# Handing one more of the last batch tiles to the path where the Tensor engine transposes every gathered feature

A Trainium2 kernel in raw Bass, reviewed for correctness before it was run.

## The reference

~~~python
import numpy as np
import jax
import jax.numpy as jnp
def _softmax(x, axis=-1):
    return jax.nn.softmax(x, axis=axis)
def _gelu(x):
    return jax.nn.gelu(x, approximate=True)
def _silu(x):
    return jax.nn.silu(x)
def _sigmoid(x):
    return jax.nn.sigmoid(x)
def _layernorm(x, axis=-1, eps=1e-05):
    m = jnp.mean(x, axis=axis, keepdims=True)
    v = jnp.var(x, axis=axis, keepdims=True)
    return (x - m) / jnp.sqrt(v + eps)
def _scatter_add(tgt, idx, src, axis=0):
    return tgt.at[idx].add(src)
def _segment_sum(src, seg, n):
    return jax.ops.segment_sum(src, seg, n)
kernel_name = 'mk_dlrm_tower_d1_rec_r8_5cd529'
def setup_inputs(seed: int=0):
    np.random.seed(seed)
    _w = jnp.asarray
    def _rec_inputs():
        import jax
        import jax.numpy as jnp
        _tk = jax.random.key(seed)
        ids = jnp.stack([jax.random.randint(jax.random.fold_in(_tk, 200 + f), (2048,), 0, v, jnp.int32) for f, v in enumerate([12500, 1250, 1250, 12500, 125000, 1250, 1250, 12500, 12500, 12500, 1000, 12500, 12500, 1000, 1250, 12500, 1250, 1000, 1250, 1000, 1250, 1000, 1250, 1000, 1000, 1250])], axis=1)
        tbl_0 = 0.05 * jax.random.normal(jax.random.fold_in(_tk, 500 + 0), (12500, 128), jnp.float32)
        tbl_1 = 0.05 * jax.random.normal(jax.random.fold_in(_tk, 500 + 1), (1250, 128), jnp.float32)
        tbl_2 = 0.05 * jax.random.normal(jax.random.fold_in(_tk, 500 + 2), (1250, 128), jnp.float32)
        tbl_3 = 0.05 * jax.random.normal(jax.random.fold_in(_tk, 500 + 3), (12500, 128), jnp.float32)
        tbl_4 = 0.05 * jax.random.normal(jax.random.fold_in(_tk, 500 + 4), (125000, 128), jnp.float32)
        tbl_5 = 0.05 * jax.random.normal(jax.random.fold_in(_tk, 500 + 5), (1250, 128), jnp.float32)
        tbl_6 = 0.05 * jax.random.normal(jax.random.fold_in(_tk, 500 + 6), (1250, 128), jnp.float32)
        tbl_7 = 0.05 * jax.random.normal(jax.random.fold_in(_tk, 500 + 7), (12500, 128), jnp.float32)
        tbl_8 = 0.05 * jax.random.normal(jax.random.fold_in(_tk, 500 + 8), (12500, 128), jnp.float32)
        tbl_9 = 0.05 * jax.random.normal(jax.random.fold_in(_tk, 500 + 9), (12500, 128), jnp.float32)
        tbl_10 = 0.05 * jax.random.normal(jax.random.fold_in(_tk, 500 + 10), (1000, 128), jnp.float32)
        tbl_11 = 0.05 * jax.random.normal(jax.random.fold_in(_tk, 500 + 11), (12500, 128), jnp.float32)
        tbl_12 = 0.05 * jax.random.normal(jax.random.fold_in(_tk, 500 + 12), (12500, 128), jnp.float32)
        tbl_13 = 0.05 * jax.random.normal(jax.random.fold_in(_tk, 500 + 13), (1000, 128), jnp.float32)
        tbl_14 = 0.05 * jax.random.normal(jax.random.fold_in(_tk, 500 + 14), (1250, 128), jnp.float32)
        tbl_15 = 0.05 * jax.random.normal(jax.random.fold_in(_tk, 500 + 15), (12500, 128), jnp.float32)
        tbl_16 = 0.05 * jax.random.normal(jax.random.fold_in(_tk, 500 + 16), (1250, 128), jnp.float32)
        tbl_17 = 0.05 * jax.random.normal(jax.random.fold_in(_tk, 500 + 17), (1000, 128), jnp.float32)
        tbl_18 = 0.05 * jax.random.normal(jax.random.fold_in(_tk, 500 + 18), (1250, 128), jnp.float32)
        tbl_19 = 0.05 * jax.random.normal(jax.random.fold_in(_tk, 500 + 19), (1000, 128), jnp.float32)
        tbl_20 = 0.05 * jax.random.normal(jax.random.fold_in(_tk, 500 + 20), (1250, 128), jnp.float32)
        tbl_21 = 0.05 * jax.random.normal(jax.random.fold_in(_tk, 500 + 21), (1000, 128), jnp.float32)
        tbl_22 = 0.05 * jax.random.normal(jax.random.fold_in(_tk, 500 + 22), (1250, 128), jnp.float32)
        tbl_23 = 0.05 * jax.random.normal(jax.random.fold_in(_tk, 500 + 23), (1000, 128), jnp.float32)
        tbl_24 = 0.05 * jax.random.normal(jax.random.fold_in(_tk, 500 + 24), (1000, 128), jnp.float32)
        tbl_25 = 0.05 * jax.random.normal(jax.random.fold_in(_tk, 500 + 25), (1250, 128), jnp.float32)
        _rk = jax.random.fold_in(_tk, 7)
        r_dense_features = -0.000520686 + 1.00062 * jax.random.normal(jax.random.fold_in(_rk, 101), (2048, 128), jnp.float32)
        W_top1 = 0.0405887 * jax.random.normal(jax.random.fold_in(_tk, 801), (607, 512), jnp.float32)
        W_top2 = 0.0441942 * jax.random.normal(jax.random.fold_in(_tk, 802), (512, 256), jnp.float32)
        W_top3 = 0.0625 * jax.random.normal(jax.random.fold_in(_tk, 803), (256, 1), jnp.float32)
        b_top1 = jnp.zeros((512,), jnp.float32)
        b_top2 = jnp.zeros((256,), jnp.float32)
        return (r_dense_features, ids, tbl_0, tbl_1, tbl_2, tbl_3, tbl_4, tbl_5, tbl_6, tbl_7, tbl_8, tbl_9, tbl_10, tbl_11, tbl_12, tbl_13, tbl_14, tbl_15, tbl_16, tbl_17, tbl_18, tbl_19, tbl_20, tbl_21, tbl_22, tbl_23, tbl_24, tbl_25, W_top1, b_top1, W_top2, b_top2, W_top3)
    r_dense_features, ids, tbl_0, tbl_1, tbl_2, tbl_3, tbl_4, tbl_5, tbl_6, tbl_7, tbl_8, tbl_9, tbl_10, tbl_11, tbl_12, tbl_13, tbl_14, tbl_15, tbl_16, tbl_17, tbl_18, tbl_19, tbl_20, tbl_21, tbl_22, tbl_23, tbl_24, tbl_25, W_top1, b_top1, W_top2, b_top2, W_top3 = _rec_inputs()
    def _L0_rec_setup():
        import jax, jax.numpy as jnp
        import numpy as np
        F = 26
        key = jax.random.key(seed)
        k1, k2 = jax.random.split(key)
        B, D = (2048, 128)
        dense_features = jax.random.normal(k1, (B, D), dtype=jnp.float32)
        sparse_features = jax.random.normal(k2, (B, F, D), dtype=jnp.float32)
        return {'dense_features': dense_features, 'sparse_features': sparse_features}
    _L0_rec_all = _L0_rec_setup()
    _L0_rec_in = {k: v for k, v in _L0_rec_all.items() if k in ()}
    del _L0_rec_all
    return {'r_dense_features': r_dense_features, 'ids': ids, 'tbl_0': tbl_0, 'tbl_1': tbl_1, 'tbl_2': tbl_2, 'tbl_3': tbl_3, 'tbl_4': tbl_4, 'tbl_5': tbl_5, 'tbl_6': tbl_6, 'tbl_7': tbl_7, 'tbl_8': tbl_8, 'tbl_9': tbl_9, 'tbl_10': tbl_10, 'tbl_11': tbl_11, 'tbl_12': tbl_12, 'tbl_13': tbl_13, 'tbl_14': tbl_14, 'tbl_15': tbl_15, 'tbl_16': tbl_16, 'tbl_17': tbl_17, 'tbl_18': tbl_18, 'tbl_19': tbl_19, 'tbl_20': tbl_20, 'tbl_21': tbl_21, 'tbl_22': tbl_22, 'tbl_23': tbl_23, 'tbl_24': tbl_24, 'tbl_25': tbl_25, 'W_top1': W_top1, 'b_top1': b_top1, 'W_top2': W_top2, 'b_top2': b_top2, 'W_top3': W_top3}
def reference(r_dense_features, ids, tbl_0, tbl_1, tbl_2, tbl_3, tbl_4, tbl_5, tbl_6, tbl_7, tbl_8, tbl_9, tbl_10, tbl_11, tbl_12, tbl_13, tbl_14, tbl_15, tbl_16, tbl_17, tbl_18, tbl_19, tbl_20, tbl_21, tbl_22, tbl_23, tbl_24, tbl_25, W_top1, b_top1, W_top2, b_top2, W_top3):
    import jax
    import jax.numpy as jnp
    def _L0_rec_ref(dense_features, sparse_features):
        import jax, jax.numpy as jnp
        import numpy as np
        F = 26
        B, D = dense_features.shape
        combined = jnp.concatenate((dense_features[:, None, :], sparse_features), axis=1)
        interactions = jnp.einsum('bfd,bgd->bfg', combined, combined)
        iu, ju = jnp.triu_indices(F + 1, k=1)
        interactions_flat = interactions[:, iu, ju]
        return jnp.concatenate((dense_features, interactions_flat), axis=1)
    e = jnp.stack([tbl_0[ids[:, 0]], tbl_1[ids[:, 1]], tbl_2[ids[:, 2]], tbl_3[ids[:, 3]], tbl_4[ids[:, 4]], tbl_5[ids[:, 5]], tbl_6[ids[:, 6]], tbl_7[ids[:, 7]], tbl_8[ids[:, 8]], tbl_9[ids[:, 9]], tbl_10[ids[:, 10]], tbl_11[ids[:, 11]], tbl_12[ids[:, 12]], tbl_13[ids[:, 13]], tbl_14[ids[:, 14]], tbl_15[ids[:, 15]], tbl_16[ids[:, 16]], tbl_17[ids[:, 17]], tbl_18[ids[:, 18]], tbl_19[ids[:, 19]], tbl_20[ids[:, 20]], tbl_21[ids[:, 21]], tbl_22[ids[:, 22]], tbl_23[ids[:, 23]], tbl_24[ids[:, 24]], tbl_25[ids[:, 25]]], axis=1)
    z = _L0_rec_ref(r_dense_features, e)
    z = z.reshape(z.shape[0], -1)
    h = jnp.concatenate([z, r_dense_features], axis=1)
    h = jnp.maximum(h @ W_top1 + b_top1, 0.0)
    h = jnp.maximum(h @ W_top2 + b_top2, 0.0)
    y = h @ W_top3
    return y
_drawn_inputs = setup_inputs
def setup_inputs(seed=0):
    import zlib
    import numpy as np
    out = dict(_drawn_inputs(seed))
    spreads = {'b_top1': (0.0, 0.1), 'b_top2': (0.0, 0.1)}
    factors = {}
    for name, (base, spread) in spreads.items():
        noise = np.random.default_rng([zlib.crc32(name.encode()), seed]).standard_normal(out[name].shape)
        drawn = base * np.exp(spread * noise) if base else spread * noise
        out[name] = jnp.asarray(drawn.astype(out[name].dtype))
    for name, factor in factors.items():
        out[name] = (out[name] * factor).astype(out[name].dtype)
    return out
~~~

## The kernel before

This version passed the check below.

~~~python
import numpy as np
import concourse.bass as bass
from concourse import mybir
from contextlib import ExitStack
F32 = mybir.dt.float32
F32R = mybir.dt.float32r
I32 = mybir.dt.int32
ALU = mybir.AluOpType
ACT = mybir.ActivationFunctionType
P = 128
D = 128
BATCH = 2048
TILES = BATCH // P
JT = 4
BLOCKS = TILES // JT
BS = JT * P
N_TABLES = 26
SMALL = (10, 13, 17, 19, 21, 23, 24)
LARGE = tuple(f for f in range(N_TABLES) if f not in SMALL)
SMALL_ROWS = 1000
CH = 8
CP = SMALL_ROWS // CH
NS, NG = len(SMALL), len(LARGE)
FIXED = 1 + NS
SLOTS = FIXED + NG
ORDER = (0,) + tuple(1 + f for f in SMALL) + tuple(1 + f for f in LARGE)
W = 32
GS = 4
GROUPS = P // GS
BANK = 512
GB = 4
BUF_BANKS = 2
BUF_GROUPS = GB * BUF_BANKS
BUFS = GROUPS // BUF_GROUPS
PAIRS = SLOTS * (SLOTS - 1) // 2
DELTAS = PAIRS // SLOTS
XW = SLOTS + DELTAS
PC = 3
PR = PAIRS // PC
H1, H2 = 512, 256
N1, N2 = H1 // P, H2 // P
VT = 15
TB = 4
TURNS = [(i, min(TB, NG - i)) for i in range(VT, NG, TB)]
TURNS_ALL = [(i, min(TB, NG - i)) for i in range(0, NG, TB)]
NT = len(TURNS)
NT_ALL = len(TURNS_ALL)
LOOKS = max(NT - 1, 1)
BEFORE_PAIRS = 7
EVEN = (NS + 1) // 2
VC = 6
ODD = NS // 2
FIRST_ALL = 14
def turns_of(tile):
    return TURNS if tile < FIRST_ALL else TURNS_ALL
def uses(j):
    return j * (NT + 1)
def last_uses(t):
    return sum(len(turns_of(tile)) for tile in range(TILES - JT + 1, t + 1))
START_USES = EVEN + NT_ALL
BLOCK_USES = uses(JT)
LOOP_USES = START_USES + BLOCK_USES * (BLOCKS - 1)
def tower_program(nc, gather_ids, small_ids, dense_cols, dense_rows, small_tables, large_tables,
                  w_pairs, w_dense, w_dense2, w2, w3, b1, b2, y):
    ctx = ExitStack()
    with ctx:
        def sb(name, shape, dt=F32):
            return ctx.enter_context(nc.sbuf_tensor(name, shape, dt))
        def sem(name):
            return ctx.enter_context(nc.semaphore(name))
        rows = [sb(f"rows{i}", [P, NG, D]) for i in range(2)]
        feats = [sb(f"feats{i}", [P, P * W]) for i in range(2)]
        fixed = sb("fixed", [P, FIXED, 2 * BS])
        onehot = [sb(f"onehot{i}", [CP, CH, BS], F32R) for i in range(2)]
        table_hi = sb("table_hi", [CP, NS, CH * D], F32R)
        table_lo = sb("table_lo", [CP, NS, CH * D], F32R)
        wanted = [sb(f"wanted{i}", [CP, BS], I32) for i in range(2)]
        row_no_i = sb("row_no_i", [CP, CH], I32)
        row_no = sb("row_no", [CP, CH])
        minus_row_no = sb("minus_row_no", [CP, CH])
        one = sb("one", [CP, 1])
        ids = [sb(f"ids{i}", [P, NG], I32) for i in range(JT)]
        ident = sb("ident", [P, P])
        diag = sb("diag", [P, SLOTS * GROUPS])
        table = sb("table", [P, W * XW])
        pairs = sb("pairs", [P, PAIRS])
        pairs_t = sb("pairs_t", [PR, PC * P])
        dense = [sb(f"dense{i}", [P, P]) for i in range(JT)]
        w1_sb = sb("w1_sb", [P, (PC + 1) * H1])
        w2_sb = sb("w2_sb", [P, N1 * H2])
        w3_sb = sb("w3_sb", [P, N2])
        b1_sb = sb("b1_sb", [P, N1])
        b2_sb = sb("b2_sb", [P, N2])
        h1 = sb("h1", [P, N1 * P])
        h2 = sb("h2", [P, N2 * P])
        y_sb = sb("y_sb", [1, 2 * P])
        turn = [ctx.enter_context(nc.psum_tensor(f"turn{i}", [P, BANK], F32)) for i in range(2)]
        prod = [ctx.enter_context(nc.psum_tensor(f"prod{i}", [P, BUF_BANKS * BANK], F32)) for i in range(2)]
        mlp_a = ctx.enter_context(nc.psum_tensor("mlp_a", [P, BANK], F32))
        mlp_b = ctx.enter_context(nc.psum_tensor("mlp_b", [P, BANK], F32))
        ids_in = [sem(f"ids_in{i}") for i in range(JT)]
        gather_begun = sem("gather_begun")
        gathered_v = [sem(f"gathered_v{i}") for i in range(2)]
        gathered_t = [sem(f"gathered_t{i}") for i in range(2)]
        turned_v = sem("turned_v")
        wanted_in = [sem(f"wanted_in{i}") for i in range(2)]
        raw_in = [sem(f"raw_in{k}") for k in range(NS)]
        dense_cols_in = sem("dense_cols_in")
        dense_in = [sem(f"dense_in{i}") for i in range(JT)]
        w_dense_in = sem("w_dense_in")
        w_in = sem("w_in")
        w1_ready = sem("w1_ready")
        ident_zero = sem("ident_zero")
        ident_ready = sem("ident_ready")
        row_no_made = sem("row_no_made")
        row_no_ready = sem("row_no_ready")
        pads_ready = sem("pads_ready")
        hi_ready = sem("hi_ready")
        lo_ready = sem("lo_ready")
        onehot_begun = sem("onehot_begun")
        distance_made = sem("distance_made")
        onehot_rest_ready = sem("onehot_rest_ready")
        onehot_ready = sem("onehot_ready")
        turn_full = sem("turn_full")
        turn_read = sem("turn_read")
        look_full = sem("look_full")
        look_read = sem("look_read")
        fixed_placed = sem("fixed_placed")
        prod_full = sem("prod_full")
        prod_read = sem("prod_read")
        table_made = sem("table_made")
        table_wrapped = sem("table_wrapped")
        pairs_ready = sem("pairs_ready")
        pairs_turned = sem("pairs_turned")
        pairs_t_ready = sem("pairs_t_ready")
        l1_full = sem("l1_full")
        h1_ready = sem("h1_ready")
        l2_full = sem("l2_full")
        h2_ready = sem("h2_ready")
        l3_full = sem("l3_full")
        y_ready = sem("y_ready")
        y_stored = sem("y_stored")
        def feats_by_slot(i):
            return feats[i][:, :].rearrange("d (b w) -> d w b", w=W)
        block = ctx.enter_context(nc.Block())
        @block.sync
        def _(sp):
            def load_wanted(blk, k):
                v = NS * blk + k
                if not (isinstance(v, int) and v < 2):
                    sp.wait_ge(onehot_ready, v if k == 0 else v - 1)
                    made = v - 1 if k == 0 else v - 2
                    if isinstance(made, int) and 1 <= made < NS:
                        sp.wait_ge(onehot_rest_ready, made)
                sp.dma_start(wanted[k % 2][:, :], small_ids[bass.ds(blk, 1), k, :].broadcast_to([CP, BS]))\
                    .then_inc(wanted_in[k % 2], 16)
            def store_result(t, j):
                sp.wait_ge(y_ready, t + 1)
                sp.dma_start(y[bass.ds(t, 1), :], y_sb[:, (j % 2) * P:(j % 2 + 1) * P]).then_inc(y_stored, 16)
            def load_table(k):
                sp.dma_start(fixed[0:CP, 1 + k, :], small_tables[k].rearrange("(p c) d -> p (c d)", c=CH))\
                    .then_inc(raw_in[k], 16)
            load_wanted(0, 0)
            load_table(0)
            load_wanted(0, 1)
            load_table(1)
            sp.dma_start(ids[1][:, :], gather_ids[1]).then_inc(ids_in[1], 16)
            load_table(2)
            load_table(3)
            sp.dma_start(fixed[:, 0, 0:BS], dense_cols[0]).then_inc(dense_cols_in, 16)
            for k in range(2, NS):
                load_wanted(0, k)
                if k + 2 < NS:
                    load_table(k + 2)
                if k == 2:
                    for j in range(2, JT):
                        sp.dma_start(ids[j][:, :], gather_ids[j]).then_inc(ids_in[j], 16)
                if k == 3:
                    sp.dma_start(w1_sb[:, PC * H1:], w_dense).then_inc(w_dense_in, 16)
                    sp.dma_start(table[:, 0:H1], w_dense2).then_inc(w_dense_in, 16)
                if k == NS - 1:
                    sp.dma_start(w1_sb[0:PR, 0:PC * H1].rearrange("p (c n) -> p c n", c=PC),
                                 w_pairs.rearrange("c p n -> p c n")).then_inc(w_in, 16)
                    sp.dma_start(w2_sb[:, :].rearrange("p (c n) -> p c n", c=N1),
                                 w2.rearrange("(c p) n -> p c n", c=N1)).then_inc(w_in, 16)
                    sp.dma_start(w3_sb[:, :], w3).then_inc(w_in, 16)
                if k == 4:
                    sp.dma_start(b1_sb[:, :], b1).then_inc(w_in, 16)
                    sp.dma_start(b2_sb[:, :], b2).then_inc(w_in, 16)
                    for j in range(JT):
                        sp.dma_start(dense[j][:, :], dense_rows[j]).then_inc(dense_in[j], 16)
            load_wanted(1, 0)
            load_wanted(1, 1)
            def step_loads(b, j, more):
                if j < JT - 1:
                    for k in range(2 * j + 2, min(2 * j + 4, NS)):
                        load_wanted(b + 1, k)
                elif more:
                    load_wanted(b + 2, 0)
                    load_wanted(b + 2, 1)
                sp.wait_ge(l1_full, JT * b + j + 1)
                sp.dma_start(ids[j][:, :], gather_ids[bass.ds(JT * b + JT + j, 1)]
                             .rearrange("a p n -> (a p) n")).then_inc(ids_in[j], 16)
                sp.dma_start(dense[j][:, :], dense_rows[bass.ds(JT * b + JT + j, 1)]
                             .rearrange("a p n -> (a p) n")).then_inc(dense_in[j], 16)
                store_result(JT * b + j, j)
            def block_loads(b, more):
                sp.wait_ge(dense_cols_in, 16 * b + 16)
                sp.dma_start(fixed[:, 0, bass.ds(BS * ((b + 1) % 2), BS)], dense_cols[bass.ds(b + 1, 1)]
                             .rearrange("a p n -> (a p) n")).then_inc(dense_cols_in, 16)
                for j in range(JT):
                    step_loads(b, j, more)
            with sp.Fori(0, BLOCKS - 2) as b:
                block_loads(b, True)
            block_loads(BLOCKS - 2, False)
            for j in range(JT):
                store_result(JT * (BLOCKS - 1) + j, j)
            sp.wait_ge(y_stored, 16 * TILES)
        @block.gpsimd
        def _(gp):
            gp.iota(row_no_i[:, :], pattern=[[1, CH]], base=0, channel_multiplier=CH).then_inc(row_no_made, 1)
            gp.memset(ident[:, :], 0.0).then_inc(ident_zero, 1)
            def gather(j, ids_use):
                gp.wait_ge(ids_in[j], 16 * ids_use)
                gp.sem_inc(gather_begun, 1)
                for g in range(NG):
                    gp.indirect_dma_start(rows[j % 2][:, g, :], None, large_tables[g],
                                          bass.IndirectOffsetOnAxis(ap=ids[j][:, g:g + 1], axis=0))\
                        .then_inc((gathered_v if g < VT else gathered_t)[j % 2], 16)
            gather(0, 1)
            gp.wait_ge(ident_zero, 1)
            gp.affine_select(out=ident[:, :], in_=ident[:, :], compare_op=ALU.not_equal, fill=1.0,
                             base=0, pattern=[[-1, P]], channel_multiplier=1).then_inc(ident_ready, 1)
            gather(1, 1)
            def refill(b, i):
                gp.wait_ge(turn_full, START_USES + BLOCK_USES * b + (uses(i - 1) + NT if i else -1))
                gp.wait_ge(turned_v, JT * b + i + 1)
                gather((2 + i) % JT, b + 1 + (2 + i) // JT)
            with gp.Fori(0, BLOCKS - 1) as b:
                for i in range(JT):
                    refill(b, i)
            refill(BLOCKS - 1, 0)
            refill(BLOCKS - 1, 1)
        @block.scalar
        def _(act):
            def empty_features(i, banks, base, turns=TURNS):
                for n, (g, m) in enumerate(turns):
                    act.wait_ge(turn_full, base + n + 1)
                    nc.scalar.activation(feats_by_slot(i)[:, FIXED + g:FIXED + g + m, :],
                                         turn[(banks + n) % 2][:, 0:m * P].rearrange("d (f b) -> d f b", f=m),
                                         ACT.Copy).then_inc(turn_read, 1)
            def empty_even(k, half, bank, base):
                act.wait_ge(turn_full, base + 1)
                nc.scalar.activation(fixed[:, 1 + k, bass.ds(BS * half, BS)], turn[bank % 2][:, :], ACT.Copy)\
                    .then_inc(turn_read, 1)
            def empty_odd(k, half, full):
                act.wait_ge(look_full, full)
                nc.scalar.activation(fixed[:, 1 + k, bass.ds(BS * half, BS)], mlp_b[:, :], ACT.Copy)\
                    .then_inc(look_read, 1)
            def read_products(tile, i):
                act.wait_ge(prod_full, BUFS * tile + i + 1)
                for s in range(GS):
                    last = nc.scalar.activation(diag_part(diag, s, i), prod_part(prod[i % 2], s), ACT.Copy)
                last.then_inc(prod_read, 1)
            act.dma_start(ids[0][:, :], gather_ids[0]).then_inc(ids_in[0], 16)
            def empty_first(k):
                if k % 2:
                    empty_odd(k, 0, k // 2 + 1)
                elif k < NS - 1:
                    empty_even(k, 0, k // 2 + START_USES % 2, k // 2)
                else:
                    empty_even(k, 0, 1, START_USES - 1)
            def one_hot_rest(k):
                act.wait_ge(wanted_in[k % 2], 16 * (k // 2 + 1))
                for c in range(VC, CH):
                    nc.scalar.activation(onehot[k % 2][:, c, :], wanted[k % 2][:, :], ACT.Abs,
                                         bias=minus_row_no[:, c:c + 1]).then_inc(distance_made, 1)
                act.wait_ge(distance_made, k * (CH - VC))
                last = nc.scalar.activation(onehot[k % 2][:, VC:CH, :], onehot[k % 2][:, VC:CH, :].bitcast(F32),
                                            ACT.Relu, bias=one[:, :], scale=-1.0)
                last.then_inc(onehot_rest_ready, 1)
            act.wait_ge(row_no_ready, 3)
            nc.scalar.activation(y_sb[0:1, 0:1], one[0:1, :], ACT.Relu)
            def round_table(k):
                act.wait_ge(raw_in[k], 16)
                nc.scalar.activation(table_hi[:, k, :], fixed[0:CP, 1 + k, :], ACT.Copy).then_inc(hi_ready, 1)
            round_table(0)
            for k in range(NS):
                if k + 1 < NS:
                    round_table(k + 1)
                if k:
                    if k >= 2:
                        if k % 2:
                            act.wait_ge(look_full, k // 2)
                        else:
                            act.wait_ge(turn_full, k // 2)
                    one_hot_rest(k)
                if k:
                    empty_first(k - 1)
            act.wait_ge(pads_ready, 2)
            empty_features(0, EVEN - 1 + START_USES % 2, EVEN - 1, TURNS_ALL)
            empty_first(NS - 1)
            for i in range(BUFS):
                read_products(0, i)
            act.wait_ge(w_in, 5 * 16)
            def copy_pairs(t):
                act.wait_ge(pairs_turned, t + 1)
                nc.scalar.activation(pairs_t[:, :], mlp_a[0:PR, 0:PC * P], ACT.Copy).then_inc(pairs_t_ready, 1)
            def finish_first_layer(t):
                act.wait_ge(l1_full, t + 1)
                for n in range(N1):
                    last = nc.scalar.activation(h1[:, n * P:(n + 1) * P], mlp_b[:, n * P:(n + 1) * P], ACT.Relu,
                                                bias=b1_sb[:, n:n + 1])
                last.then_inc(h1_ready, 1)
            def finish_second_layer(t):
                act.wait_ge(l2_full, t + 1)
                for n in range(N2):
                    last = nc.scalar.activation(h2[:, n * P:(n + 1) * P], mlp_a[:, n * P:(n + 1) * P], ACT.Relu,
                                                bias=b2_sb[:, n:n + 1])
                last.then_inc(h2_ready, 1)
            def copy_result(t, j):
                act.wait_ge(l3_full, t + 1)
                if j:
                    act.wait_ge(y_stored, 16 * t)
                nc.scalar.activation(y_sb[:, (j % 2) * P:(j % 2 + 1) * P], mlp_b[0:1, 0:P],
                                     ACT.Copy).then_inc(y_ready, 1)
            def step(b, j):
                base = START_USES + BLOCK_USES * b + uses(j)
                bank = uses(j)
                t = JT * b + j
                empty_features((j + 1) % 2, bank, base)
                if j:
                    empty_odd(2 * j - 1, (b + 1) % 2, ODD * (b + 1) + j)
                copy_pairs(t)
                empty_even(2 * j, (b + 1) % 2, bank + NT, base + NT)
                finish_first_layer(t)
                read_products(t + 1, 0)
                read_products(t + 1, 1)
                finish_second_layer(t)
                read_products(t + 1, 2)
                copy_result(t, j)
                read_products(t + 1, 3)
            with act.Fori(0, BLOCKS - 1) as b:
                for j in range(JT):
                    step(b, j)
            for t in range(TILES - JT, TILES - 1):
                copy_pairs(t)
                empty_features((t + 1) % 2, last_uses(t), LOOP_USES + last_uses(t), turns_of(t + 1))
                finish_first_layer(t)
                for i in range(BUFS):
                    read_products(t + 1, i)
                finish_second_layer(t)
                copy_result(t, t % JT)
            copy_pairs(TILES - 1)
            finish_first_layer(TILES - 1)
            finish_second_layer(TILES - 1)
            copy_result(TILES - 1, JT - 1)
        @block.vector
        def _(dve):
            def one_hot(k, cs, use):
                if cs[0] == 0:
                    dve.wait_ge(wanted_in[k % 2], 16 * use)
                for c in cs:
                    made = nc.vector.tensor_scalar(onehot[k % 2][:, c, :], wanted[k % 2][:, :], row_no[:, c:c + 1],
                                                   None, ALU.is_equal)
                made.then_inc(onehot_begun if cs[-1] < VC - 1 else onehot_ready, 1)
            def place_fixed(i, j, half):
                nc.vector.tensor_copy(feats_by_slot(i)[:, 0:FIXED, :],
                                      fixed[:, :, bass.ds(BS * half + j * P, P)]).then_inc(fixed_placed, 1)
            def turn_rows(i, arrivals, quadrants=range(P // W)):
                dve.wait_ge(gathered_v[i], 16 * VT * arrivals)
                for qb in quadrants:
                    for qd in range(D // W):
                        last = nc.vector.transpose(
                            feats_by_slot(i)[W * qd:W * (qd + 1), FIXED:FIXED + VT, W * qb:W * (qb + 1)],
                            rows[i][W * qb:W * (qb + 1), 0:VT, W * qd:W * (qd + 1)])
                if quadrants[-1] == P // W - 1:
                    last.then_inc(turned_v, 1)
            def make_pairs(tile):
                dve.wait_ge(prod_read, BUFS * (tile + 1))
                nc.vector.transpose(table[:, :].rearrange("p (f g) -> p g f", g=XW)[:, 0:SLOTS, :],
                                    diag[:, :].rearrange("p (g n) -> p g n", n=GROUPS)).then_inc(table_made, 1)
                dve.wait_ge(table_made, tile + 1)
                rows_of = table[:, :].rearrange("p (f g) -> p f g", g=XW)[:, SLOTS - DELTAS:SLOTS, :]
                nc.vector.tensor_copy(rows_of[:, :, SLOTS:XW], rows_of[:, :, 0:DELTAS]).then_inc(table_wrapped, 1)
                dve.wait_ge(table_wrapped, tile + 1)
                if not (isinstance(tile, int) and tile == 0):
                    dve.wait_ge(pairs_turned, tile)
                nc.vector.tensor_copy(pairs[:, :].rearrange("p (f k) -> p f k", k=DELTAS),
                                      table[:, 1:1 + SLOTS * (XW + 1)]
                                      .rearrange("p (f g) -> p f g", g=XW + 1)[:, :, 0:DELTAS])\
                    .then_inc(pairs_ready, 1)
            nc.vector.memset(one[:, :], 1.0).then_inc(row_no_ready, 1)
            dve.wait_ge(row_no_made, 1)
            nc.vector.tensor_copy(row_no[:, :], row_no_i[:, :]).then_inc(row_no_ready, 1)
            nc.vector.tensor_scalar(minus_row_no[:, :], row_no_i[:, :], -1.0, None, ALU.mult).then_inc(row_no_ready, 1)
            for i in range(2):
                nc.vector.memset(feats[i][:, :].rearrange("d (b w) -> d b w", w=W)[:, :, SLOTS:W], 0.0)\
                    .then_inc(pads_ready, 1)
            dve.wait_ge(row_no_ready, 3)
            for k in range(NS):
                if k >= 2:
                    if k % 2:
                        dve.wait_ge(look_full, k // 2)
                    else:
                        dve.wait_ge(turn_full, k // 2)
                if k:
                    one_hot(k, range(VC), k // 2 + 1)
                else:
                    one_hot(0, range(CH // 2), 1)
                    one_hot(0, range(CH // 2, CH), 1)
                dve.wait_ge(hi_ready, k + 1)
                nc.vector.tensor_tensor(table_lo[:, k, :], fixed[0:CP, 1 + k, :],
                                        table_hi[:, k, :].bitcast(F32), ALU.subtract).then_inc(lo_ready, 1)
            dve.wait_ge(w_dense_in, 32)
            nc.vector.tensor_tensor(w1_sb[:, PC * H1:], w1_sb[:, PC * H1:], table[:, 0:H1], ALU.add)\
                .then_inc(w1_ready, 1)
            dve.wait_ge(turn_read, EVEN - 1)
            dve.wait_ge(look_read, ODD)
            dve.wait_ge(dense_cols_in, 16)
            nc.vector.tensor_copy(feats_by_slot(0)[:, 0:FIXED - 1, :], fixed[:, 0:FIXED - 1, 0:P])
            dve.wait_ge(turn_read, START_USES)
            nc.vector.tensor_copy(feats_by_slot(0)[:, FIXED - 1:FIXED, :], fixed[:, FIXED - 1:FIXED, 0:P])\
                .then_inc(fixed_placed, 1)
            dve.sem_inc(turned_v, 1)
            one_hot(0, range(CH), EVEN + 1)
            turn_rows(1, 1, range(2))
            make_pairs(0)
            turn_rows(1, 1, range(2, P // W))
            def step(b, j, look_up, more, turn_next):
                base = START_USES + BLOCK_USES * b
                t = JT * b + j
                even, odd = EVEN * (b + 1), ODD * (b + 1)
                if j < JT - 1:
                    place_fixed((j + 1) % 2, j + 1, b % 2)
                if look_up and j < JT - 1:
                    dve.wait_ge(look_full, odd + j)
                    one_hot(2 * j + 1, range(CH), odd + j + 1)
                    dve.wait_ge(turn_full, base + uses(j + 1))
                    one_hot(2 * j + 2, range(CH), even + j + 2)
                if j == JT - 1:
                    dve.wait_ge(turn_read, base + BLOCK_USES)
                    dve.wait_ge(look_read, ODD * (b + 2))
                    dve.wait_ge(dense_cols_in, 16 * (b + 2))
                    place_fixed((j + 1) % 2, 0, (b + 1) % 2)
                    if more:
                        one_hot(0, range(CH), even + EVEN + 1)
                if turn_next:
                    turn_rows(j % 2, 2 * b + j // 2 + 2, range(2))
                make_pairs(t + 1)
                if turn_next:
                    turn_rows(j % 2, 2 * b + j // 2 + 2, range(2, P // W))
            with dve.Fori(0, BLOCKS - 2) as b:
                for j in range(JT):
                    step(b, j, True, True, True)
            for j in range(JT):
                step(BLOCKS - 2, j, True, False, True)
            for j in range(JT - 1):
                step(BLOCKS - 1, j, False, False, TILES - JT + j + 2 < FIRST_ALL)
        @block.tensor
        def _(pe):
            def turn_bank(bank, filled):
                if not (isinstance(filled, int) and filled < 2):
                    pe.wait_ge(turn_read, filled - 1)
                return turn[bank % 2]
            def look_up_one(k, bank, c, part, first, final):
                return nc.tensor.matmul(bank[:, :], part[:, k, c * D:(c + 1) * D], onehot[k % 2][:, c, :],
                                        start=first, stop=final)
            def look_up_part(k, bank, chunks):
                last = None
                for c in chunks:
                    look_up_one(k, bank, c, table_hi, c == 0, False)
                    last = look_up_one(k, bank, c, table_lo, False, c == CH - 1)
                return last
            def look_up_first(k, bank):
                pe.wait_ge(hi_ready, k + 1)
                if k == 0:
                    pe.wait_ge(onehot_begun, 1)
                else:
                    pe.wait_ge(onehot_ready, k + 1)
                for c in range(CH):
                    if k == 0 and c == CH // 2:
                        pe.wait_ge(onehot_ready, 1)
                    if k and c == VC:
                        pe.wait_ge(onehot_rest_ready, k)
                    look_up_one(k, bank, c, table_hi, c == 0, False)
                pe.wait_ge(lo_ready, k + 1)
                for c in range(CH):
                    last = look_up_one(k, bank, c, table_lo, False, c == CH - 1)
                return last
            def turn_features(i, arrivals, bank, filled, turns=TURNS, odd=None, ready=0, tile=None):
                if turns[0][0] < VT:
                    pe.wait_ge(gathered_v[i], 16 * VT * arrivals)
                for n, (g, m) in enumerate(turns):
                    if g + m > VT >= g:
                        pe.wait_ge(gathered_t[i], 16 * (NG - VT) * arrivals)
                    to = turn_bank(bank + n, filled + n)
                    for f in range(m):
                        last = nc.tensor.transpose(to[:, f * P:(f + 1) * P], rows[i][:, g + f, :], ident[:, :])
                    last.then_inc(turn_full, 1)
                    if odd is not None and n < LOOKS:
                        if n == 0:
                            pe.wait_ge(y_ready, tile - 1)
                            pe.wait_ge(onehot_ready, ready)
                        looked = look_up_part(odd, mlp_b, range(CH * n // LOOKS, CH * (n + 1) // LOOKS))
                        if n == LOOKS - 1:
                            looked.then_inc(look_full, 1)
            def products(tile, parity, i):
                n = BUFS * tile + i
                if not (isinstance(n, int) and n < 2):
                    pe.wait_ge(prod_read, n - 1)
                x = feats[parity]
                for g in range(BUF_GROUPS):
                    own = x[:, (i * BUF_GROUPS + g) * P:(i * BUF_GROUPS + g + 1) * P]
                    at = (g // GB) * BANK + (g % GB) * GS * SLOTS
                    last = nc.tensor.matmul(prod[i % 2][:, at:at + GS * SLOTS], own,
                                            own.rearrange("d (s w) -> d s w", w=W)[:, :, 0:SLOTS],
                                            start=True, stop=True)
                last.then_inc(prod_full, 1)
            for k in range(NS):
                if k == NS - 1:
                    pe.wait_ge(ident_ready, 1)
                    turn_features(0, 1, EVEN - 1 + START_USES % 2, EVEN - 1, TURNS_ALL)
                if k % 2:
                    if k > 1:
                        pe.wait_ge(look_read, k // 2)
                    look_up_first(k, mlp_b).then_inc(look_full, 1)
                elif k < NS - 1:
                    look_up_first(k, turn_bank(k // 2 + START_USES % 2, k // 2)).then_inc(turn_full, 1)
                else:
                    look_up_first(k, turn_bank(1, START_USES - 1)).then_inc(turn_full, 1)
            pe.wait_ge(turn_read, START_USES)
            pe.wait_ge(fixed_placed, 1)
            for i in range(BUFS):
                products(0, 0, i)
            pe.wait_ge(w1_ready, 1)
            pe.wait_ge(w_in, 5 * 16)
            def turn_pairs(t):
                pe.wait_ge(pairs_ready, t + 1)
                for c in range(PC):
                    last = nc.tensor.transpose(mlp_a[0:PR, c * P:(c + 1) * P], pairs[:, c * PR:(c + 1) * PR],
                                               ident[:, :])
                last.then_inc(pairs_turned, 1)
            def first_layer(b, j):
                t = JT * b + j
                pe.wait_ge(pairs_t_ready, t + 1)
                pe.wait_ge(dense_in[j], 16 * (b + 1))
                if not (isinstance(t, int) and t == 0):
                    pe.wait_ge(y_ready, t)
                for n in range(N1):
                    for c in range(PC):
                        nc.tensor.matmul(mlp_b[:, n * P:(n + 1) * P], w1_sb[0:PR, c * H1 + n * P:c * H1 + (n + 1) * P],
                                         pairs_t[:, c * P:(c + 1) * P], start=(c == 0), stop=False)
                    last = nc.tensor.matmul(mlp_b[:, n * P:(n + 1) * P],
                                            w1_sb[:, PC * H1 + n * P:PC * H1 + (n + 1) * P],
                                            dense[j][:, :], start=False, stop=True)
                last.then_inc(l1_full, 1)
            def second_layer(t):
                pe.wait_ge(h1_ready, t + 1)
                for n in range(N2):
                    for c in range(N1):
                        last = nc.tensor.matmul(mlp_a[:, n * P:(n + 1) * P],
                                                w2_sb[:, c * H2 + n * P:c * H2 + (n + 1) * P],
                                                h1[:, c * P:(c + 1) * P], start=(c == 0), stop=(c == N1 - 1))
                last.then_inc(l2_full, 1)
            def third_layer(t):
                pe.wait_ge(h2_ready, t + 1)
                for c in range(N2):
                    last = nc.tensor.matmul(mlp_b[0:1, 0:P], w3_sb[:, c:c + 1],
                                            h2[:, c * P:(c + 1) * P], start=(c == 0), stop=(c == N2 - 1))
                last.then_inc(l3_full, 1)
            def step(b, j):
                base = START_USES + BLOCK_USES * b + uses(j)
                bank = uses(j)
                t = JT * b + j
                turn_features((j + 1) % 2, 2 * b + (j + 1) // 2 + 1, bank, base, TURNS,
                              2 * j - 1 if j else None, NS * (b + 1) + 2 * j, t + 1)
                even = turn_bank(bank + NT, base + NT)
                pe.wait_ge(onehot_ready, NS * (b + 1) + 2 * j + 1)
                before = 0 if j else BEFORE_PAIRS
                look_up_part(2 * j, even, range(before))
                turn_pairs(t)
                look_up_part(2 * j, even, range(before, CH)).then_inc(turn_full, 1)
                if j:
                    pe.wait_ge(look_read, ODD * (b + 1) + j)
                first_layer(b, j)
                wait_for_features(t + 1, base + NT)
                products(t + 1, (j + 1) % 2, 0)
                products(t + 1, (j + 1) % 2, 1)
                second_layer(t)
                products(t + 1, (j + 1) % 2, 2)
                third_layer(t)
                products(t + 1, (j + 1) % 2, 3)
            def wait_for_features(t, turns):
                pe.wait_ge(turn_read, turns)
                pe.wait_ge(fixed_placed, t + 1)
                if not (isinstance(t, int) and t >= FIRST_ALL):
                    pe.wait_ge(turned_v, t + 1)
            with pe.Fori(0, BLOCKS - 1) as b:
                for j in range(JT):
                    step(b, j)
            for t in range(TILES - JT, TILES - 1):
                turn_pairs(t)
                turn_features((t + 1) % 2, (t + 1) // 2 + 1, last_uses(t), LOOP_USES + last_uses(t), turns_of(t + 1))
                first_layer(t // JT, t % JT)
                wait_for_features(t + 1, LOOP_USES + last_uses(t + 1))
                for i in range(BUFS):
                    products(t + 1, (t + 1) % 2, i)
                second_layer(t)
                third_layer(t)
            turn_pairs(TILES - 1)
            first_layer(BLOCKS - 1, JT - 1)
            second_layer(TILES - 1)
            third_layer(TILES - 1)
def prod_part(buf, s):
    return buf[W * s:W * (s + 1), :].rearrange("p (k r) -> p k r", k=BUF_BANKS)[:, :, 0:GB * GS * SLOTS]\
        .rearrange("p k (g r) -> p k g r", g=GB)[:, :, :, s * SLOTS:(s + 1) * SLOTS]
def diag_part(diag, s, i):
    return diag[W * s:W * (s + 1), :].rearrange("p (f n) -> p n f", n=GROUPS)[
        :, i * BUF_GROUPS:(i + 1) * BUF_GROUPS, :].rearrange("p (k g) f -> p k g f", k=BUF_BANKS)
def kernel(**inputs):
    import concourse.bacc as bacc
    from concourse import mybir as _mybir
    from concourse.bass_utils import run_bass_kernel_spmd
    arr = {k: np.ascontiguousarray(v) for k, v in inputs.items()}
    ids, x, w1 = arr["ids"], arr["r_dense_features"], arr["W_top1"]
    by_column = ids.reshape(TILES, GS, GROUPS, N_TABLES).transpose(0, 2, 1, 3).reshape(TILES, P, N_TABLES)
    x_column = x.reshape(TILES, GS, GROUPS, D).transpose(0, 2, 1, 3).reshape(BLOCKS, BS, D)
    first = np.arange(SLOTS).repeat(DELTAS)
    second = (first + np.tile(np.arange(1, DELTAS + 1), SLOTS)) % SLOTS
    a, c = np.array(ORDER)[first], np.array(ORDER)[second]
    lo, hi = np.minimum(a, c), np.maximum(a, c)
    pair_row = D + lo * SLOTS - lo * (lo + 1) // 2 + hi - lo - 1
    feeds = {
        "gather_ids": by_column[:, :, list(LARGE)],
        "small_ids": by_column.reshape(BLOCKS, BS, N_TABLES)[:, :, list(SMALL)].transpose(0, 2, 1),
        "dense_cols": x_column.transpose(0, 2, 1),
        "dense_rows": x.reshape(TILES, P, D).transpose(0, 2, 1),
        **{f"tbl_{f}": arr[f"tbl_{f}"] for f in range(N_TABLES)},
        "w_pairs": w1[pair_row].reshape(PC, PR, H1),
        "w_dense": w1[:D],
        "w_dense2": w1[D + PAIRS:],
        "w2": arr["W_top2"],
        "w3": arr["W_top3"].reshape(N2, P).T,
        "b1": arr["b_top1"].reshape(N1, P).T,
        "b2": arr["b_top2"].reshape(N2, P).T,
    }
    feeds = {f"in_{k}": np.ascontiguousarray(v) for k, v in feeds.items()}
    nc = bacc.Bacc("TRN2", target_bir_lowering=False, num_devices=1)
    ap = {k: nc.dram_tensor(k, v.shape, _mybir.dt.from_np(v.dtype), kind="ExternalInput").ap()
          for k, v in feeds.items()}
    y = nc.dram_tensor("out_y", (TILES, P), F32, kind="ExternalOutput").ap()
    tower_program(nc, ap["in_gather_ids"], ap["in_small_ids"], ap["in_dense_cols"], ap["in_dense_rows"],
                  [ap[f"in_tbl_{f}"] for f in SMALL], [ap[f"in_tbl_{f}"] for f in LARGE],
                  ap["in_w_pairs"], ap["in_w_dense"], ap["in_w_dense2"], ap["in_w2"], ap["in_w3"],
                  ap["in_b1"], ap["in_b2"], y)
    r = run_bass_kernel_spmd(nc, [feeds], core_ids=[0])
    return r.results[0]["out_y"].reshape(BATCH, 1)
~~~

## The change

The last tiles have no table look-ups for a following block, so the Tensor engine has time to spare there. Lowering `FIRST_ALL` from 14 to 13 makes tile 13 use `TURNS_ALL`: all 19 gathered tables are transposed on the Tensor engine in five banks and copied out by the Scalar engine, as already happens for tiles 14 and 15. The bank and semaphore arithmetic follows through `turns_of` and `last_uses`, and the wait on the Vector engine's transposes drops away for that tile.

~~~diff
--- before.py
+++ after.py
@@ -49,9 +49,9 @@
 BEFORE_PAIRS = 7
 EVEN = (NS + 1) // 2
 VC = 6
 ODD = NS // 2
-FIRST_ALL = 14
+FIRST_ALL = 13
 def turns_of(tile):
     return TURNS if tile < FIRST_ALL else TURNS_ALL
 def uses(j):
     return j * (NT + 1)
~~~

## The check

The check is the build for the chip, then a run in the instruction-level simulator with its race detector on. The run must end, and the outputs must be finite and agree with the reference within bounds. The ways it can end:

A. it passes
B. a data race: two accesses to the same memory (SBUF, PSUM or DRAM) that nothing orders, a PSUM bank conflict among them
C. a semaphore race: a wait that different increments can meet, or an increment or clear that is not ordered with a wait and can change what the wait sees
D. deadlock or hang: instructions wait on each other for ever, whether the build finds the cycle, the simulator stops, or the run times out
E. NaN or inf turns up in an output or on the way
F. wrong values: finite, but they differ from the reference by more than the check allows
G. a read of memory that was never written or still holds another tile's data, or an access out of bounds
H. the build refuses the kernel: no space, an operand or instruction that the hardware rules do not allow, or a check of the builder such as low-precision accumulation
I. the chip stops the program with an error

## The review, before the run

The constants come first. `TURNS` is `[(15, 4)]`, so NT = 1. `TURNS_ALL` has five entries, so NT_ALL = 5. START_USES = 9, BLOCK_USES = 8 and LOOP_USES = 33. `last_uses(12..15)` was 0, 1, 6, 11 and is now 0, 5, 10, 15.

**Turn banks and counts (safe).** For tile 13 the Tensor engine and the Scalar engine both start at bank 0 and base 33, for five uses. Tile 14 starts at bank 5 and base 38. Bank parity is continuous, `turn_bank` waits `filled - 1`, and `wait_for_features(13, 38)` matches the 38 increments of `turn_read`.

**`feats[1]`, slots 8 to 22 (doubtful).** The Vector engine is meant to stop turning tile 13, but the code that turns it does not consult `FIRST_ALL`.
- Step (b, j) turns tile 4b+j+2. Tile 13 therefore belongs to b = 2, j = 3, which is `step(BLOCKS - 2, j, True, False, True)` with a literal True.
- The only use of the constant on that engine is `TILES - JT + j + 2 < FIRST_ALL`. It tests 14, 15 and 16, and it was already False for all three.
- So the Vector engine still runs `turn_rows(1, 7, ...)` for tile 13, while the Scalar engine now also writes slots `FIXED + g` for g = 0..18.

For ordering, that step runs quadrants 0 and 1, then `make_pairs(12)`, then quadrants 2 and 3. `pairs_ready` reaches 13 before the second half. The Tensor engine passes `turn_pairs(12)` on that value and enters `turn_features(1, 7, 0, 33, TURNS_ALL)`. The Scalar engine waits only for `pairs_turned` and `turn_full` before it writes slots 8..11 over all 128 columns.

Nothing on that path waits for `turned_v` to reach 14. The eight remaining Vector transposes write columns 64..127 of the same slots, unordered with the Scalar copies. Both writers store the same values, but it is still an unordered write against a write. The Trainium skill's Architecture page says engines run in parallel and synchronise only through semaphores. In the version before, the Scalar engine wrote only slots 23..26 here, which were disjoint.

**`rows[1]` (doubtful).** `refill(BLOCKS - 1, 1)` gathers tile 15 over tile 13's rows.
- Its wait is `START_USES + BLOCK_USES * b + uses(0) + NT` = 33 + 1 = 34, plus `turned_v` >= 14.
- The value 34 was the only Tensor turn of tile 13. Now it is the first of five, and the last is 38.
- The `turned_v` wait is met because the Vector engine still turns tile 13. It orders the Vector engine's reads but not the Tensor engine's.
- The gathers into `rows[1][:, 4.., :]` are therefore unordered with the transposes of turns 1 to 4, which still read those rows.

**`gathered_t[1]` (doubtful, later).** Tile 13 waits for 16·4·7 = 448 at its fourth turn, (12, 4). The tile 15 gather may be issued after the first turn, so its increments are not ordered with that wait. These increments come from tables g >= 15, after the gathers that already conflict on `rows[1]`. The gather also waits for the Vector engine's second half, so the `feats[1]` conflict comes earlier.

**`turned_v` dropped from `wait_for_features(13, ...)`.** `fixed_placed` >= 14 comes from `place_fixed` in step (3, 0), after `turn_rows` in the Vector queue. The products are still ordered after those writes.

**Progress (safe).** `turn_full` reaches 34 and `turned_v` reaches 14, so the gathers issue. The `gathered_v[1]` wait of 16·15·7 matches tiles 1, 3, ..., 13. No wait exceeds its supply.

**Build, initialisation, numerics (safe).** No shape, dtype or allocation changes. Pads are cleared and all slots written. The fp32 transposes are the same kind that tiles 14 and 15 already used.

The least trusted place is tile 13's double ownership: the literal True in `step(BLOCKS - 2, ...)` against `turns_of(13)`. The refill threshold of 34 comes next.

A 3%, B 88%, C 5%, D 1%, E 0%, F 2%, G 1%, H 0%, I 0%.
Forecast: B

## The result

The version failed with a data race.

~~~text
RaceCondition: Single-core race (core 0)
WRITE(feats1) without proper synchronization with prior op WRITE(feats1) which is DVE instruction #479, but this WRITE is only synchronized with DVE instructions through #478.
Prior Instruction I-1937 : DVE StreamTranspose wait:S[gathered_v1]>=1680 out=[dt.float32@feats1_set+2056:[[4096, 32], [1, 15], [32, 32]]] in=[dt.float32@rows1_set+155648:[[2432, 32], [128, 15], [1, 32]]] 
Current Instruction I-1228 : ACT Activation wait:S[turn_full]>=34 out=[dt.float32@feats1_set+8:[[4096, 128], [1, 4], [32, 128]]] in=[dt.float32@turn0_set:[[512, 128], [1, 512]], 0, 1, 0] func=ActivationFunctionType.Copy  update:S[turn_read]++1
~~~

## The repair

A later version passed the same check. Against the failing version:

~~~diff
--- before.py
+++ after.py
@@ -38,6 +38,8 @@
 PC = 3
 PR = PAIRS // PC
 H1, H2 = 512, 256
+SECOND_AFTER = (1, 1, 1, 3)
+THIRD_AFTER = (2, 2, 2, 3)
 N1, N2 = H1 // P, H2 // P
 VT = 15
 TB = 4
@@ -50,7 +52,7 @@
 EVEN = (NS + 1) // 2
 VC = 6
 ODD = NS // 2
-FIRST_ALL = 13
+FIRST_ALL = TILES - 1
 def turns_of(tile):
     return TURNS if tile < FIRST_ALL else TURNS_ALL
 def uses(j):
@@ -138,8 +140,14 @@
         l2_full = sem("l2_full")
         h2_ready = sem("h2_ready")
         l3_full = sem("l3_full")
+        tail_l1_full = sem("tail_l1_full")
+        tail_h1_ready = sem("tail_h1_ready")
+        tail_l2_full = sem("tail_l2_full")
+        tail_h2_ready = sem("tail_h2_ready")
         y_ready = sem("y_ready")
         y_stored = sem("y_stored")
+        def tail_bank(n):
+            return prod[n // BUF_BANKS][:, (n % BUF_BANKS) * BANK:(n % BUF_BANKS) * BANK + P]
         def feats_by_slot(i):
             return feats[i][:, :].rearrange("d (b w) -> d w b", w=W)
         block = ctx.enter_context(nc.Block())
@@ -318,11 +326,11 @@
                     last = nc.scalar.activation(h2[:, n * P:(n + 1) * P], mlp_a[:, n * P:(n + 1) * P], ACT.Relu,
                                                 bias=b2_sb[:, n:n + 1])
                 last.then_inc(h2_ready, 1)
-            def copy_result(t, j):
+            def copy_result(t, j, bank=mlp_b):
                 act.wait_ge(l3_full, t + 1)
                 if j:
                     act.wait_ge(y_stored, 16 * t)
-                nc.scalar.activation(y_sb[:, (j % 2) * P:(j % 2 + 1) * P], mlp_b[0:1, 0:P],
+                nc.scalar.activation(y_sb[:, (j % 2) * P:(j % 2 + 1) * P], bank[0:1, 0:P],
                                      ACT.Copy).then_inc(y_ready, 1)
             def step(b, j):
                 base = START_USES + BLOCK_USES * b + uses(j)
@@ -334,12 +342,12 @@
                 copy_pairs(t)
                 empty_even(2 * j, (b + 1) % 2, bank + NT, base + NT)
                 finish_first_layer(t)
-                read_products(t + 1, 0)
-                read_products(t + 1, 1)
-                finish_second_layer(t)
-                read_products(t + 1, 2)
-                copy_result(t, j)
-                read_products(t + 1, 3)
+                for i in range(BUFS):
+                    read_products(t + 1, i)
+                    if i == SECOND_AFTER[j]:
+                        finish_second_layer(t)
+                    if i == THIRD_AFTER[j]:
+                        copy_result(t, j)
             with act.Fori(0, BLOCKS - 1) as b:
                 for j in range(JT):
                     step(b, j)
@@ -350,10 +358,18 @@
                 for i in range(BUFS):
                     read_products(t + 1, i)
                 finish_second_layer(t)
-                copy_result(t, t % JT)
+                if t < TILES - 2:
+                    copy_result(t, t % JT)
             copy_pairs(TILES - 1)
-            finish_first_layer(TILES - 1)
-            finish_second_layer(TILES - 1)
+            copy_result(TILES - 2, JT - 2, turn[0])
+            for n in range(N1):
+                act.wait_ge(tail_l1_full, n + 1)
+                nc.scalar.activation(h1[:, n * P:(n + 1) * P], tail_bank(n), ACT.Relu, bias=b1_sb[:, n:n + 1])\
+                    .then_inc(tail_h1_ready, 1)
+            for n in range(N2):
+                act.wait_ge(tail_l2_full, n + 1)
+                nc.scalar.activation(h2[:, n * P:(n + 1) * P], turn[n][:, 0:P], ACT.Relu, bias=b2_sb[:, n:n + 1])\
+                    .then_inc(tail_h2_ready, 1)
             copy_result(TILES - 1, JT - 1)
         @block.vector
         def _(dve):
@@ -563,10 +579,10 @@
                                                 w2_sb[:, c * H2 + n * P:c * H2 + (n + 1) * P],
                                                 h1[:, c * P:(c + 1) * P], start=(c == 0), stop=(c == N1 - 1))
                 last.then_inc(l2_full, 1)
-            def third_layer(t):
+            def third_layer(t, bank=mlp_b):
                 pe.wait_ge(h2_ready, t + 1)
                 for c in range(N2):
-                    last = nc.tensor.matmul(mlp_b[0:1, 0:P], w3_sb[:, c:c + 1],
+                    last = nc.tensor.matmul(bank[0:1, 0:P], w3_sb[:, c:c + 1],
                                             h2[:, c * P:(c + 1) * P], start=(c == 0), stop=(c == N2 - 1))
                 last.then_inc(l3_full, 1)
             def step(b, j):
@@ -585,12 +601,12 @@
                     pe.wait_ge(look_read, ODD * (b + 1) + j)
                 first_layer(b, j)
                 wait_for_features(t + 1, base + NT)
-                products(t + 1, (j + 1) % 2, 0)
-                products(t + 1, (j + 1) % 2, 1)
-                second_layer(t)
-                products(t + 1, (j + 1) % 2, 2)
-                third_layer(t)
-                products(t + 1, (j + 1) % 2, 3)
+                for i in range(BUFS):
+                    products(t + 1, (j + 1) % 2, i)
+                    if i == SECOND_AFTER[j]:
+                        second_layer(t)
+                    if i == THIRD_AFTER[j]:
+                        third_layer(t)
             def wait_for_features(t, turns):
                 pe.wait_ge(turn_read, turns)
                 pe.wait_ge(fixed_placed, t + 1)
@@ -607,11 +623,34 @@
                 for i in range(BUFS):
                     products(t + 1, (t + 1) % 2, i)
                 second_layer(t)
-                third_layer(t)
+                if t < TILES - 2:
+                    third_layer(t)
+            pe.wait_ge(dense_in[JT - 1], 16 * BLOCKS)
+            pe.wait_ge(prod_read, BUFS * TILES)
+            for n in range(N1):
+                nc.tensor.matmul(tail_bank(n), w1_sb[:, PC * H1 + n * P:PC * H1 + (n + 1) * P], dense[JT - 1][:, :],
+                                 start=True, stop=False)
+            pe.wait_ge(h2_ready, TILES - 1)
             turn_pairs(TILES - 1)
-            first_layer(BLOCKS - 1, JT - 1)
-            second_layer(TILES - 1)
-            third_layer(TILES - 1)
+            third_layer(TILES - 2, turn[0])
+            pe.wait_ge(pairs_t_ready, TILES)
+            for n in range(N1):
+                for c in range(PC):
+                    last = nc.tensor.matmul(tail_bank(n), w1_sb[0:PR, c * H1 + n * P:c * H1 + (n + 1) * P],
+                                            pairs_t[:, c * P:(c + 1) * P], start=False, stop=(c == PC - 1))
+                last.then_inc(tail_l1_full, 1)
+            pe.wait_ge(y_ready, TILES - 1)
+            for n in range(N2):
+                for c in range(N1):
+                    pe.wait_ge(tail_h1_ready, c + 1)
+                    last = nc.tensor.matmul(turn[n][:, 0:P], w2_sb[:, c * H2 + n * P:c * H2 + (n + 1) * P],
+                                            h1[:, c * P:(c + 1) * P], start=(c == 0), stop=(c == N1 - 1))
+                last.then_inc(tail_l2_full, 1)
+            for c in range(N2):
+                pe.wait_ge(tail_h2_ready, c + 1)
+                last = nc.tensor.matmul(mlp_b[0:1, 0:P], w3_sb[:, c:c + 1], h2[:, c * P:(c + 1) * P],
+                                        start=(c == 0), stop=(c == N2 - 1))
+            last.then_inc(l3_full, 1)
 def prod_part(buf, s):
     return buf[W * s:W * (s + 1), :].rearrange("p (k r) -> p k r", k=BUF_BANKS)[:, :, 0:GB * GS * SLOTS]\
         .rearrange("p k (g r) -> p k g r", g=GB)[:, :, :, s * SLOTS:(s + 1) * SLOTS]
~~~

## Which parts matter

Each of these was run through the same check:

- only the part of the repair at lines 41 to 41 (from `N1, N2 = H1 // P, H2 // P`) of the failing version: failed with a data race, as before
- only the part of the repair at lines 53 to 143 (from `FIRST_ALL = 13`) of the failing version: passed the check
- only the part of the repair at lines 321 to 325 (from `def copy_result(t, j):`) of the failing version: failed with a data race, as before

## Why

`FIRST_ALL` is read in three places: `turns_of(tile)`, the skip of the `turned_v` wait in `wait_for_features`, and one argument of the Vector engine's last loop. With 13, `turns_of(13)` becomes `TURNS_ALL`. The Tensor engine now transposes all 19 gathered features of tile 13, and the Scalar engine copies them to slots 8 to 26 of `feats[1]`.

The Vector engine's work on tile 13 is not governed by the constant. `step(b, j)` turns tile 4b + j + 2, so tile 13 belongs to b = 2, j = 3. That trip comes from `step(BLOCKS - 2, j, True, False, True)`, whose last argument is a literal. The test `TILES - JT + j + 2 < FIRST_ALL` covers only 14, 15 and 16, and it is False for all three with 14 and with 13. Slots 8 to 22 of tile 13 therefore have two writers.

The message can be counted out.
- The Vector wait `gathered_v1>=1680` is 16·15·7, the seventh arrival in `rows[1]`, which is tile 13.
- Its output offset 2056 is 64·32 + 8, so column 64, slot 8. Its input offset 155648 is 64·2432, so partition 64. This is the first transpose of `turn_rows(..., range(2, P // W))`, the second half.
- The Scalar copy waits for `turn_full>=34`, which is base 33 plus one, the first of tile 13's five turns. It writes slots 8 to 11 over all 128 columns.

In Vector code order, the first half comes first, then `make_pairs(12)`, then the second half. `make_pairs(12)` raises `pairs_ready` to 13. That releases `turn_pairs(12)`, then `turn_features(1, 7, 0, 33, TURNS_ALL)`, then the Scalar copy. This chain orders the copy after the pair copy of `make_pairs(12)` and no further. That fits the tool's words "only synchronized with DVE instructions through #478", with #479 the next instruction.

In the version with 14, the Scalar engine wrote only slots 23 to 26 of tile 13. These are disjoint from the Vector engine's slots.

The repair line that matters is `FIRST_ALL = TILES - 1`, which is 15. Tile 13 returns to `TURNS`, so slots 8 to 22 have the Vector engine as sole writer. Tile 14 also goes back: the test gives 14 < 15, the Vector engine turns it, and `wait_for_features(14, ...)` again waits for `turned_v`. Apart from tile 0, whose calls name `TURNS_ALL` directly, tile 15 alone uses it.

The part at lines 53 to 143 passed on its own. Besides this line it adds only the tail semaphores and `tail_bank`, which nothing uses when that part stands alone. The parts at line 41 and at lines 321 to 325 left the race. The reordered layers, the tail banks and the new last-tile sequence have nothing to do with it. This is a cure, because the second writer is gone. It gives up the aim of moving tile 13 to the Tensor engine. Going back to 14 is the other value shown to pass.

Keeping tile 13 on `TURNS_ALL` would need more (not run). One way is for the literal to become a test against `FIRST_ALL`. The last refill's wait for `turned_v` at 14 must then be replaced, since the counter would stop at 13. Its `turn_full` threshold must rise from 34 to 38.

That threshold points at a second hazard, which the tool did not reach. `refill(BLOCKS - 1, 1)` gathers tile 15 into `rows[1]` once `turn_full` is 34 and `turned_v` is 14. In the failing version, the Tensor engine's turns 35 to 38 still read tile 13's rows there. By the code nothing orders the two; no run isolates it. The same holds for the `gathered_t[1]` wait at the fourth turn.

## On a chip

The reported pair alone would do little harm on a chip, because both engines write the same transposed values of the same rows. The early refill of `rows[1]` could put tile 15's rows into tile 13's features and give wrong results. This rests on the code and on the Trainium skill's Architecture page, which says engines are ordered only by semaphores; no chip run is shown.

## The review in hindsight

The review was right, on the buffer and the pair of instructions the tool named. The deciding step was to map `step(b, j)` to tile 4b + j + 2 and find that tile 13 falls under "a literal True", while the test on `FIRST_ALL` "was already False for all three". It then followed `pairs_ready` to 13 and saw that it releases the Scalar copy before the Vector engine's second half. It also said why the version before was safe: slots 23 to 26 were disjoint.

There is one small flaw. "Both writers store the same values" is stated for the whole conflict. The review's next section shows that turns 1 to 4 (counted from 0) may read rows already overwritten by the gather of tile 15, so the statement is secure only for the first turn. This did not affect the forecast.

## What to carry to other kernels

When a constant moves a piece of work from one engine to another, list every place that decides who does that work, including literal arguments in unrolled calls that the constant never reaches. Then check that each buffer region has exactly one writer for each tile at the new value. Recheck the thresholds of waits that release a buffer for reuse: a count that marked the last read may now mark only the first. Equal values from two writers do not excuse missing order, since the race detector refuses the unordered write itself.
